# A change to a kernel

A Trainium2 kernel in raw Bass. Each change is traced through the code before it is run; then its result is given, and at the end why.

## The inputs

From the reference program:

~~~python
kernel_name = 'mk_perceiver_d1_seqx_r2_a02c39'
~~~

The reference program's inputs, by name, type and shape:

~~~text
x: float32 [32, 32, 512]
ctx_1024: float32 [32, 257, 512]
mask_BxS2_bf1: bool [32, 257]
L0_xattn_Wq: float32 [512, 512]
L0_xattn_bq: float32 [512]
L0_xattn_Wkv: float32 [512, 1024]
L0_xattn_bkv: float32 [1024]
L0_xattn_Wo: float32 [512, 512]
L0_xattn_bo: float32 [512]
L0_attn_c_attn_kernel: float32 [1536, 512]
L0_attn_c_attn_bias: float32 [1536]
L0_attn_c_proj_kernel: float32 [512, 512]
L0_attn_c_proj_bias: float32 [512]
L0_ffn_gate_w: float32 [8, 512]
L0_ffn_gate_b: float32 [8]
L0_ffn_expert_w: float32 [8, 512, 512]
L0_ffn_expert_b: float32 [8, 512]
~~~

## The kernel

This version passes the check below. Parts that the changes do not touch are left out, as marked.

~~~python
from contextlib import ExitStack
import numpy as np
import concourse.bass as bass
from concourse import mybir
F32 = mybir.dt.float32
F32R = mybir.dt.float32r
U8 = mybir.dt.uint8
U32 = mybir.dt.uint32
ALU = mybir.AluOpType
ACT = mybir.ActivationFunctionType
AX = mybir.AxisListType
P = 128
B, S, D, LK = 32, 32, 512, 257
H, HD = 16, 32
KC = D // P
G = H // 4
TILES = B * S // P
BT = P // S
NE = 8
LKP = LK + 1
EPS = 1e-5
X_SCALE = 64.0 ** -0.5
BLOW = 8.0
A_SCALE = float(np.float32(1.0) / np.sqrt(np.float32(HD)))
WK, WQ, WV, WO, AQ, AK, AV, AP_, E0 = range(9)
SLOT = (0, 1, 2, 3, 1, 0, 2, 3)
R_BQ, R_BV, R_BO, R_AQ, R_AK, R_AV, R_AP = range(7)
C_ID = 0
C_COSK = C_ID + P
C_SINK = C_COSK + LKP
C_COSQ = C_SINK + LKP
C_SINQ = C_COSQ + HD // 2
C_HMX = C_SINQ + HD // 2
C_HMS = C_HMX + 4
C_CAUSAL = C_HMS + 4
C_EYE = C_CAUSAL + S
C_SAME = C_EYE + S
C_ALL = C_SAME + P
def constants():
    inv = (1.0 / 10000.0 ** (np.arange(0, HD, 2, dtype=np.float32) / np.float32(HD))).astype(np.float32)
    def angles(n):
        pos = np.float32(10.0) * (np.arange(n, dtype=np.float32) / np.float32(n))
        return (pos[:, None] * inv).astype(np.float32).astype(np.float64)
# ... lines 44 to 58 left out
def perceiver(nc, x_in, ctx_in, ctx_last_in, mask_in, w_in, bias_in, bias_cols_in, gate_w_in, gate_b_in,
              expert_b_in, const_in, out):
    with ExitStack() as top:
        def sem(name):
            return top.enter_context(nc.semaphore(name))
        def sbuf(stack, name, shape, dt=F32):
            return stack.enter_context(nc.sbuf_tensor(name, shape, dt))
# ... lines 66 to 68 left out
        whi = [sbuf(top, f"whi{i}", [P, KC, D], F32R) for i in range(4)]
        wlo = [sbuf(top, f"wlo{i}", [P, KC, D], F32R) for i in range(4)]
        wraw = [sbuf(top, f"wraw{i}", [P, KC, D]) for i in range(2)]
# ... lines 72 to 81 left out
        bank = [top.enter_context(nc.psum_tensor(f"bank{i}", [P, 512], F32)) for i in range(4)]
        quad = top.enter_context(nc.psum_tensor("quad", [P, 4, 512], F32))
# ... lines 84 to 87 left out
        s_whi, s_wlo = sem("weight_hi_done"), sem("weight_lo_done")
# ... lines 89 to 93 left out
        def mm3(pe, psum, ahi, alo, bhi, blo, chunks=KC, before=None):
            for c in range(chunks):
                if before is not None:
                    before(c)
                pe.matmul(psum, ahi(c), bhi(c), start=(c == 0), stop=False)
                pe.matmul(psum, ahi(c), blo(c), start=False, stop=False)
                last = pe.matmul(psum, alo(c), bhi(c), start=False, stop=(c == chunks - 1))
            return last
        def raw_count(n):
            return 16 * (n // 2 + n % 2)
        def ln_dve_stats(dve, n, xt):
            dve.bn_stats(stats[:], xt).then_inc(s_stats, 1)
            dve.wait_ge(s_stats, n + 1)
            dve.memset(tick[:, G:G + 1], 0.0)
            dve.bn_aggr(mv[:], stats[:]).then_inc(s_mv, 1)
            dve.wait_ge(s_mv, n + 1)
            dve.tensor_scalar(vareps[:], mv[:, 1:2], EPS, None, ALU.add).then_inc(s_var, 1)
        def ln_pool(pool, n):
            pool.wait_ge(s_var, n + 1)
            pool.tensor_tensor(rstd[:], vareps[:], neghalf[:], ALU.pow).then_inc(s_rstd, 1)
        with ExitStack() as ph:
            def sb(name, shape, dt=F32):
                return sbuf(ph, name, shape, dt)
# ... lines 117 to 172 left out
            def _(sp):
                def weight(n):
                    if n == WK + 2:
                        sp.wait_ge(s_wklo, KC)
                    elif n > WK + 2:
                        sp.wait_ge(s_wlo, n - 2)
                    sp.dma_start(wraw[n % 2][:], w_in[n]).then_inc(s_wraw[n % 2], 16)
                def ctx(b, j):
                    sp.dma_start(craw[j % 2][:], ctx_in[b]).then_inc(s_ctx[j % 2], 16)
                ctx(0, 0)
                for c in range(KC):
                    sp.dma_start(wraw[0][:, c, :], w_in[WK][:, c, :]).then_inc(s_wk[c], 16)
                sp.dma_start(x[:, 0, :], x_in[0:P, :]).then_inc(s_x0, 16)
                sp.dma_start(const[:], const_in).then_inc(s_const, 16)
# ... lines 187 to 197 left out
                def step(t, j, last):
                    b = t * BT + j
                    if not (last and j >= BT - 2):
                        sp.wait_ge(s_clo, b + 1)
                        ctx(b + 2, j)
                def body(t, last=False):
                    for j in range(BT):
                        step(t, j, last)
# ... lines 206 to 219 left out
            def _(pool):
                pool.memset(neghalf[:], -0.5).then_inc(s_zero, 1)
                def k_sin(b):
                    pool.wait_ge(s_kev, (b + 1) * 4)
                    if not (isinstance(b, int) and b == 0):
                        pool.wait_ge(s_kr, b)
                    pool.tensor_tensor(ksin[:], kb[:], sink, ALU.mult).then_inc(s_ksin, 1)
                def p_last(b):
                    pool.wait_ge(s_norm, (b + 1) * G)
                    if not (isinstance(b, int) and b == 0):
                        pool.wait_ge(s_last, b)
                    pool.tensor_tensor(pdiag[:], pr[:, :, LK - 1].unsqueeze(2).to_broadcast([P, G, S]), eye,
                                       ALU.mult).then_inc(s_pdiag, 1)
                def q_blocks(b, t, j):
                    pool.wait_ge(s_qt, t + 1)
                    if not (isinstance(b, int) and b < 2):
                        pool.wait_ge(s_sc, (b - 1) * G)
                    q = qt[:, :, j * S:(j + 1) * S].unsqueeze(2).to_broadcast([P, G, 4, S])
                    pool.tensor_tensor(qbd[j % 2][:].rearrange("p g (h q) -> p g h q", h=4), q, hmx,
                                       ALU.mult).then_inc(s_qbd, 1)
# ... lines 240 to 243 left out
                def wo_lo():
                    pool.wait_ge(s_whi, WO)
                    pool.wait_ge(s_wlo, WO - 1)
                    pool.tensor_tensor(wlo[WO][:], wraw[WO % 2][:], whi[WO][:].bitcast(F32),
                                       ALU.subtract).then_inc(s_wlo, 1)
                def body(t, last=False):
                    for j in range(BT):
                        if not (last and j == BT - 1):
                            if j < BT - 1:
                                q_blocks(t * BT + j + 1, t, j + 1)
                            else:
                                q_blocks(t * BT + BT, t + 1, 0)
                            k_sin(t * BT + j + 1)
                        p_last(t * BT + j)
                        if j == 0:
                            ln_pool(pool, t + 1)
                        if j == 0 and isinstance(t, int) and t == 0:
                            wo_lo()
# ... lines 262 to 267 left out
            def _(act):
                def w_hi(n):
                    act.wait_ge(s_wraw[n % 2], raw_count(n))
                    act.activation(whi[SLOT[n]][:], wraw[n % 2][:], ACT.Copy).then_inc(s_whi, 1)
                def ctx_hi_at(t, j2):
                    b = t * BT + j2
                    act.wait_ge(s_ctx[j2 % 2], (t * 2 + j2 // 2 + 1) * 16)
                    if not (isinstance(b, int) and b < 2):
                        act.wait_ge(s_proj, (b - 1) * 6)
                    act.activation(chi[j2 % 2][:], craw[j2 % 2][:], ACT.Copy).then_inc(s_chi, 1)
                def k_evac(b, m):
                    act.wait_ge(s_proj, b * 6 + m + 1)
                    if m == 0 and not (isinstance(b, int) and b == 0):
                        act.wait_ge(s_kcos, b)
                        act.wait_ge(s_ksin, b)
                    act.activation(kb[:, m, :], proj[m % 3][:, 0:LKP], ACT.Identity,
                                   bias=bias_cols[:, m:m + 1]).then_inc(s_kev, 1)
                def exp(b, g):
                    n = b * G + g
                    act.wait_ge(s_sm, n + 1)
                    if not (isinstance(b, int) and b == 0):
                        act.wait_ge(s_ptp, n - G + 1)
                        if g == 0:
                            act.wait_ge(s_pdiag, b)
                    act.activation(pr[:, g, 0:LK], sm[g % 2][:], ACT.Exp, bias=nmax[:, g:g + 1], scale=-1.0,
                                   accum_out=rsum[:, g:g + 1]).then_inc(s_exp, 1)
                def pt_evac(b, g):
                    n = b * G + g
                    act.wait_ge(s_ptp, n + 1)
                    if not (isinstance(b, int) and n < 2):
                        act.wait_ge(s_av, n - 1)
                    act.activation(pt[g % 2][:], ptp[:, 0:2 * P], ACT.Copy).then_inc(s_pt, 1)
                def o_hi(b, t, j):
                    act.wait_ge(s_osum, b + 1)
                    if j == 0 and not (isinstance(t, int) and t == 0):
                        act.wait_ge(s_wo, t)
                    act.activation(othi[:, :, j * S:(j + 1) * S], osum[:], ACT.Copy).then_inc(s_ohi, 1)
                def mask_bias(b, j):
                    if not (isinstance(b, int) and b < 2):
                        act.wait_ge(s_sm, (b - 1) * G)
                    act.activation(mb[j % 2][:], maskb8[:, b, :], ACT.Copy, bias=-3e38, scale=3e38).then_inc(s_mb, 1)
                def xt_hi(t):
                    act.wait_ge(s_xtp, t + 1)
                    if not (isinstance(t, int) and t == 0):
                        act.wait_ge(s_qmm, t)
                    act.activation(xthi[:], extra.rearrange("p (c n) -> p c n", c=KC), ACT.Copy).then_inc(s_xthi, 1)
                def qt_evac(t):
                    act.wait_ge(s_qtp, t + 1)
                    if not (isinstance(t, int) and t == 0):
                        act.wait_ge(s_qbd, t * BT)
                    act.activation(qt[:], extra.rearrange("p (g n) -> p g n", g=G), ACT.Copy).then_inc(s_qt, 1)
                ctx_hi_at(0, 0)
                for c in range(KC):
                    act.wait_ge(s_wk[c], 16)
                    act.activation(whi[WK][:, c, :], wraw[0][:, c, :], ACT.Copy).then_inc(s_wkhi, 1)
                act.wait_ge(s_biask, 16)
                k_evac(0, 0)
# ... lines 325 to 329 left out
                act.activation(chi[1][:, :, 0:B], craw[1][:, :, 0:B], ACT.Copy).then_inc(s_clhi, 1)
                w_hi(WV)
                act.wait_ge(s_vl, 1)
                ctx_hi_at(0, 1)
                w_hi(WO)
                qt_evac(0)
                act.wait_ge(s_maskin, 16)
                mask_bias(0, 0)
                def body(t, last=False):
                    for j in range(BT):
                        b = t * BT + j
                        more = not (last and j == BT - 1)
                        if more:
                            k_evac(b + 1, 0)
                        if j == 3 and not last:
                            qt_evac(t + 1)
                        if j == 1:
                            xt_hi(t + 1)
                        exp(b, 0)
                        if not (j == 0 and isinstance(t, int) and t == 0):
                            o_hi(b - 1, t if j > 0 else t - 1, (j + BT - 1) % BT)
                        if more:
                            k_evac(b + 1, 1)
                        exp(b, 1)
                        if more:
                            k_evac(b + 1, 2)
                        pt_evac(b, 0)
                        exp(b, 2)
                        if more:
                            k_evac(b + 1, 3)
                            mask_bias(b + 1, j + 1)
                        pt_evac(b, 1)
                        exp(b, 3)
                        if not (last and j >= BT - 2):
                            ctx_hi_at(t, j + 2)
                        pt_evac(b, 2)
                        pt_evac(b, 3)
                        if last and j == 0:
                            act.wait_ge(s_qmm, TILES)
                            w_hi(AQ)
                        if last and j == 2:
                            act.wait_ge(s_proj, B * 6)
                            w_hi(AK)
                            w_hi(AV)
                body(0)
                with act.Fori(1, TILES - 1) as t:
                    body(t)
                body(TILES - 1, last=True)
                o_hi(B - 1, TILES - 1, BT - 1)
            @block.vector
            def _(dve):
                def w_lo(n):
                    dve.wait_ge(s_whi, n)
                    dve.tensor_tensor(wlo[SLOT[n]][:], wraw[n % 2][:], whi[SLOT[n]][:].bitcast(F32),
                                      ALU.subtract).then_inc(s_wlo, 1)
                def ctx_lo(b, j):
                    dve.wait_ge(s_chi, b + 1)
                    dve.tensor_tensor(clo[j % 2][:], craw[j % 2][:], chi[j % 2][:].bitcast(F32),
                                      ALU.subtract).then_inc(s_clo, 1)
                def ln(t, xt):
                    ln_dve_stats(dve, t, xt)
                    dve.wait_ge(s_rstd, t + 1)
                    if not (isinstance(t, int) and t == 0):
                        dve.wait_ge(s_xtp, t)
                    dve.tensor_scalar(xn[:], xt, mv[:, 0:1], rstd[:, 0:1], ALU.subtract,
                                      ALU.mult).then_inc(s_xn, 1)
                def xt_lo(t):
                    dve.wait_ge(s_xthi, t + 1)
                    dve.tensor_tensor(xtlo[:], extra.rearrange("p (c n) -> p c n", c=KC), xthi[:].bitcast(F32),
                                      ALU.subtract).then_inc(s_xtlo, 1)
                def q_rope(t):
                    dve.wait_ge(s_qmm, t + 1)
# ... lines 402 to 415 left out
                def k_cos(b):
                    dve.wait_ge(s_kev, (b + 1) * 4)
                    dve.tensor_tensor(kcos[:], kb[:], cosk, ALU.mult).then_inc(s_kcos, 1)
# ... lines 419 to 429 left out
                def v_evac(b, j, c):
                    dve.wait_ge(s_proj, b * 6 + 4 + c + 1)
                    if c == 0 and not (isinstance(b, int) and b < 2):
                        dve.wait_ge(s_av, (b - 1) * G)
                    dve.tensor_tensor(v[j % 2][:, c, :], proj[(4 + c) % 3][:], bias[:, R_BV, :],
                                      ALU.add).then_inc(s_vev, 1)
                def masked(b, j, g):
                    n = b * G + g
                    dve.wait_ge(s_sc, n + 1)
                    if g == 0:
                        dve.wait_ge(s_mb, b + 1)
                    if not (isinstance(b, int) and n < 2):
                        dve.wait_ge(s_exp, n - 1)
                    dve.memset(tick[:, g:g + 1], 0.0)
                    dve.tensor_tensor_reduce(sm[g % 2][:], score[g % 2][:, 0:LK], mb[j % 2][:], -BLOW, 3.4e38,
                                             ALU.add, ALU.min, nmax[:, g:g + 1]).then_inc(s_sm, 1)
                def norm(b, g):
                    n = b * G + g
                    dve.wait_ge(s_exp, n + 1)
                    dve.reciprocal(rinv[:, g:g + 1], rsum[:, g:g + 1]).then_inc(s_rinv, 1)
                    dve.wait_ge(s_rinv, n + 1)
                    dve.tensor_scalar(pr[:, g, 0:LK], pr[:, g, 0:LK], rinv[:, g:g + 1], None,
                                      ALU.mult).then_inc(s_norm, 1)
                def o_sum(b):
                    dve.wait_ge(s_last, b + 1)
                    dve.tensor_tensor(olast[:], plast.rearrange("p (g q) -> p g q", g=G),
                                      vlast[:, :, b].unsqueeze(2).to_broadcast([P, G, S]), ALU.mult).then_inc(s_olast, 1)
                    dve.wait_ge(s_olast, b + 1)
                    dve.tensor_tensor(osum[:], av.rearrange("p (g q) -> p g q", g=G), olast[:], ALU.add).then_inc(s_osum, 1)
                def o_lo(b, j):
                    dve.wait_ge(s_ohi, b + 1)
                    dve.tensor_tensor(otlo[:, :, j * S:(j + 1) * S], osum[:],
                                      othi[:, :, j * S:(j + 1) * S].bitcast(F32), ALU.subtract).then_inc(s_olo, 1)
                def add_out(t):
                    dve.wait_ge(s_wo, t + 1)
                    dve.tensor_tensor(x[:, t, :], extra, x[:, t, :], ALU.add).then_inc(s_xwo, 1)
                    dve.wait_ge(s_xwo, t + 1)
                    dve.tensor_tensor(x[:, t, :], x[:, t, :], bias[:, R_BO, :], ALU.add).then_inc(s_xb, 1)
                ctx_lo(0, 0)
                for c in range(KC):
                    dve.wait_ge(s_wkhi, c + 1)
                    dve.tensor_tensor(wlo[WK][:, c, :], wraw[0][:, c, :], whi[WK][:, c, :].bitcast(F32),
                                      ALU.subtract).then_inc(s_wklo, 1)
                dve.wait_ge(s_x0, 16)
                dve.wait_ge(s_zero, 1)
# ... lines 475 to 480 left out
                dve.tensor_tensor(clo[1][:, :, 0:B], craw[1][:, :, 0:B], chi[1][:, :, 0:B].bitcast(F32),
                                  ALU.subtract).then_inc(s_cllo, 1)
                w_lo(WV)
                dve.wait_ge(s_bias, 16)
# ... lines 485 to 494 left out
                def body(t, first=False, last=False):
                    for j in range(BT):
                        b = t * BT + j
                        more = not (last and j == BT - 1)
                        if j == 1:
                            xt_lo(t + 1)
                        masked(b, j, 0)
                        if not (first and j == 0):
                            o_sum(b - 1)
                        masked(b, j, 1)
                        if not (first and j == 0):
                            o_lo(b - 1, (j + BT - 1) % BT)
                        norm(b, 0)
                        masked(b, j, 2)
                        norm(b, 1)
                        if j == 0 and not first:
                            add_out(t - 1)
                        masked(b, j, 3)
                        norm(b, 2)
                        if more:
                            k_cos(b + 1)
                        norm(b, 3)
                        if more:
                            k_rotate(b + 1, j + 1)
                            v_evac(b + 1, j + 1, 0)
                        if not (last and j >= BT - 2):
                            ctx_lo(b + 2, j)
                        if j == 0:
                            ln(t + 1, x[:, 0 if last else t + 1, :])
                        if j == 2 and not last:
                            q_rope(t + 1)
                        if more:
                            v_evac(b + 1, j + 1, 1)
                        if last and j == 0:
                            w_lo(AQ)
                        if last and j == 2:
                            w_lo(AK)
                            w_lo(AV)
                        if last and j == 3:
                            ln(TILES + 1, x[:, 1, :])
                body(0, first=True)
                with dve.Fori(1, TILES - 1) as t:
                    body(t)
                body(TILES - 1, last=True)
                o_sum(B - 1)
                o_lo(B - 1, BT - 1)
                add_out(TILES - 1)
            @block.tensor
            def _(pe):
                def xn_transposed(t):
                    pe.wait_ge(s_xn, t + 1)
                    if not (isinstance(t, int) and t == 0):
                        pe.wait_ge(s_qt, t)
                    if not (isinstance(t, int) and t <= 1):
                        pe.wait_ge(s_xwo, t - 1)
                    for c in range(KC):
                        last = pe.transpose(extra[:, c * P:(c + 1) * P], xn[:, c * P:(c + 1) * P], ident)
                    last.then_inc(s_xtp, 1)
                def q_product(t):
                    pe.wait_ge(s_xtlo, t + 1)
                    mm3(pe, extra, lambda c: xthi[:, c, :], lambda c: xtlo[:, c, :],
                        lambda c: whi[WQ][:, c, :], lambda c: wlo[WQ][:, c, :]).then_inc(s_qmm, 1)
                def q_transposed(t):
                    pe.wait_ge(s_qr, t + 1)
                    for g in range(G):
                        last = pe.transpose(extra[:, g * P:(g + 1) * P], qr[:, g, :], ident)
                    last.then_inc(s_qtp, 1)
                def wk_chunk(c):
                    pe.wait_ge(s_wklo, c + 1)
                def k_product(b, j, m):
# ... lines 565 to 573 left out
                    mm3(pe, proj[m % 3][:, 0:LKP],
                        lambda c: whi[WK][:, c, m * P:(m + 1) * P], lambda c: wlo[WK][:, c, m * P:(m + 1) * P],
                        lambda c: chi[j % 2][:, c, :], lambda c: clo[j % 2][:, c, :],
                        before=wk_chunk if isinstance(b, int) and b == 0 and m == 0 else None).then_inc(s_proj, 1)
                def v_product(b, j, u, part):
                    psum = proj[(4 + u) % 3][:]
                    if part == 0:
                        pe.wait_ge(s_kev, b * 4 + 2 + u)
                    for c in (0, 1) if part == 0 else (2, 3):
                        hi, lo = (a[j % 2][:, c, u * P:(u + 1) * P] for a in (chi, clo))
                        pe.matmul(psum, hi, whi[WV][:, c, :], start=(c == 0), stop=False)
                        pe.matmul(psum, hi, wlo[WV][:, c, :], start=False, stop=False)
                        last = pe.matmul(psum, lo, whi[WV][:, c, :], start=False, stop=(c == KC - 1))
                    if part == 1:
                        last.then_inc(s_proj, 1)
                def scores(b, j, g):
                    n = b * G + g
                    if g == 0:
                        pe.wait_ge(s_kr, b + 1)
                        pe.wait_ge(s_qbd, b + 1)
                    if not (isinstance(b, int) and n < 2):
                        pe.wait_ge(s_sm, n - 1)
                    pe.matmul(score[g % 2][:, 0:LK], qbd[j % 2][:, g, :], kr[j % 2][:, g, 0:LK],
                              start=True, stop=True).then_inc(s_sc, 1)
                def probs_transposed(b, g):
                    n = b * G + g
                    pe.wait_ge(s_norm, n + 1)
                    if not (isinstance(b, int) and n == 0):
                        pe.wait_ge(s_pt, n)
                    for c in range(2):
                        last = pe.transpose(ptp[:, c * P:(c + 1) * P], pr[:, g, c * P:(c + 1) * P], ident)
                    last.then_inc(s_ptp, 1)
                def attend(b, t, j, g):
                    n = b * G + g
                    pe.wait_ge(s_pt, n + 1)
                    if g == 0:
                        pe.wait_ge(s_vev, b * 2 + 2)
                        if not (isinstance(b, int) and b == 0):
                            pe.wait_ge(s_osum, b)
                    for c in range(2):
                        for h in range(4):
                            cols = slice(h * HD, h * HD + HD)
                            last = pe.matmul(av[cols, g * S:(g + 1) * S],
                                             v[j % 2][:, c, g * P + h * HD:g * P + h * HD + HD],
                                             pt[g % 2][:, c * P + h * S:c * P + h * S + S], start=(c == 0), stop=(c == 1))
                    last.then_inc(s_av, 1)
                def last_spread(b):
                    pe.wait_ge(s_pdiag, b + 1)
                    pe.matmul(plast, const[:, C_SAME:C_SAME + P], pdiag[:].rearrange("p g q -> p (g q)"),
                              start=True, stop=True).then_inc(s_last, 1)
                def self_product(u):
                    if u == 0:
                        pe.wait_ge(s_xtlo, TILES + 1)
                    pe.wait_ge(s_wlo, AQ + u)
                    if u == 0:
                        pe.wait_ge(s_kev, B * 4)
                    else:
                        pe.wait_ge(s_vev, B * 2 - 2 + u)
                    w = SLOT[AQ + u]
                    mm3(pe, bank[u][:], lambda c: xthi[:, c, :], lambda c: xtlo[:, c, :],
                        lambda c: whi[w][:, c, :], lambda c: wlo[w][:, c, :]).then_inc((s_qp, s_kp, s_vp)[u], 1)
                def out_product(t):
                    pe.wait_ge(s_olo, t * BT + BT)
                    if isinstance(t, int) and t == TILES - 1:
                        pe.wait_ge(s_xtlo, TILES + 1)
                    else:
                        pe.wait_ge(s_qt, t + 2)
                    pe.wait_ge(s_wlo, WO)
                    mm3(pe, extra, lambda c: othi[:, c, :], lambda c: otlo[:, c, :],
                        lambda c: whi[WO][:, c, :], lambda c: wlo[WO][:, c, :]).then_inc(s_wo, 1)
                for m in range(4):
                    k_product(0, 0, m)
                pe.wait_ge(s_const, 16)
                xn_transposed(0)
                pe.wait_ge(s_wlo, WQ)
                q_product(0)
                pe.wait_ge(s_wlo, WV)
                pe.wait_ge(s_cllo, 1)
                for g in range(G):
# ... lines 653 to 662 left out
                def body(t, first=False, last=False):
                    for j in range(BT):
                        b = t * BT + j
                        more = not (last and j == BT - 1)
                        if more:
                            k_product(b + 1, j + 1, 0)
                        scores(b, j, 0)
                        if not (first and j == 0):
                            last_spread(b - 1)
                        if j == 1:
                            xn_transposed(t + 1)
                        if j == 3 and not last:
                            q_transposed(t + 1)
                        if more:
                            k_product(b + 1, j + 1, 1)
                        scores(b, j, 1)
                        if more:
                            k_product(b + 1, j + 1, 2)
                        else:
                            self_product(0)
                        probs_transposed(b, 0)
                        if j == 0 and not first:
                            out_product(t - 1)
                        scores(b, j, 2)
                        if more:
                            k_product(b + 1, j + 1, 3)
                        probs_transposed(b, 1)
                        scores(b, j, 3)
                        if more:
                            v_product(b + 1, j + 1, 0, 0)
                        else:
                            self_product(1)
                        attend(b, t, j, 0)
                        if more:
                            v_product(b + 1, j + 1, 0, 1)
                        probs_transposed(b, 2)
                        attend(b, t, j, 1)
                        if more:
                            v_product(b + 1, j + 1, 1, 0)
                        else:
                            self_product(2)
                        probs_transposed(b, 3)
                        attend(b, t, j, 2)
                        if more:
                            v_product(b + 1, j + 1, 1, 1)
                        if j == 1 and not last:
                            q_product(t + 1)
                        attend(b, t, j, 3)
                body(0, first=True)
                with pe.Fori(1, TILES - 1) as t:
                    body(t)
                body(TILES - 1, last=True)
                last_spread(B - 1)
                out_product(TILES - 1)
        with ExitStack() as ph:
            def sb(name, shape, dt=F32):
                return sbuf(ph, name, shape, dt)
            bias = [craw[r // 2][:].rearrange("p c n -> p (c n)")[:, r % 2 * D:(r % 2 + 1) * D] for r in range(4)]
            qkv = [sb(f"{n}_self", [P, D]) for n in "qkv"]
            qt = sb("qt2", [P, H, S])
            kt = sb("kt2", [P, H, S])
            kbd = sb("kbd", [P, H, P])
            pbd = sb("pbd", [P, H, P])
            sm = sb("sm2", [P, G * BT, S])
            smax = sb("smax2", [P, G * BT])
            ssum = sb("ssum2", [P, G * BT])
            sinv = sb("sinv2", [P, G * BT])
            othi = sb("othi2", [P, G, P], F32R)
            otlo = sb("otlo2", [P, G, P], F32R)
# ... lines 732 to 740 left out
            gate_b = sb("gate_b", [P, NE])
# ... lines 742 to 772 left out
            def over_k(a):
                return a.unsqueeze(2).to_broadcast([P, G * BT, S])
            def first(t):
                return isinstance(t, int) and t == 0
            ring = [bank[i][:] for i in range(4)] + [quad[:, i, :] for i in range(4)]
# ... lines 778 to 780 left out
            def _(sp):
                sp.dma_start(gate_w[:], gate_w_in).then_inc(s_gw, 16)
                sp.dma_start(gate_b[:], gate_b_in.unsqueeze(0).partition_broadcast(P)).then_inc(s_gb, 16)
                sp.dma_start(expert_b[:], expert_b_in).then_inc(s_eb, 16)
                def weight(n, slot):
                    sp.wait_ge(s_wlo, n - 2)
                    sp.dma_start(wraw[slot][:], w_in[n]).then_inc(s_wraw[slot], 16)
                with sp.Fori(0, NE // 2) as i:
                    for s in range(2):
# ... lines 790 to 795 left out
            def _(pool):
                pool.iota(iota[:], [[1, NE]], base=0, channel_multiplier=0,
                          allow_small_or_imprecise_dtypes=True).then_inc(s_iota, 1)
                def less_max(t):
                    pool.wait_ge(s_max, t + 1)
                    pool.tensor_tensor(sm[:], sm[:], over_k(smax[:]), ALU.subtract).then_inc(s_msub, 1)
                def norm(t):
                    pool.wait_ge(s_sinv, t + 1)
                    pool.tensor_tensor(sm[:], sm[:], over_k(sinv[:]), ALU.mult).then_inc(s_norm, 1)
                def ffn_ln(t):
                    pool.wait_ge(s_var3, t + 1)
                    pool.tensor_tensor(rstd3[:], vareps3[:], neghalf[:], ALU.pow).then_inc(s_rstd3, 1)
                def proj_bias(t):
                    pool.wait_ge(s_xn, TILES + t + 1)
                    pool.tensor_tensor(x[:, t, :], x[:, t, :], bias[R_AP - R_AQ], ALU.add).then_inc(s_xpb, 1)
                def body(t, depth=2, last=False):
                    if depth >= 1:
                        norm(t - 1)
                    if depth >= 2:
                        ffn_ln(t - 2)
                    if depth >= 1 and not last:
                        ln_pool(pool, TILES + t + 1)
                    proj_bias(t)
                    less_max(t)
                pool.wait_ge(s_whi, AP_)
                pool.wait_ge(s_wlo, AP_ - 1)
                pool.tensor_tensor(wlo[SLOT[AP_]][:], wraw[AP_ % 2][:], whi[SLOT[AP_]][:].bitcast(F32),
                                   ALU.subtract).then_inc(s_wlo, 1)
                pool.wait_ge(s_bias2, 32)
                body(0, depth=0)
                body(1, depth=1)
                with pool.Fori(2, TILES - 1) as t:
                    body(t)
                body(TILES - 1, last=True)
                norm(TILES - 1)
                ffn_ln(TILES - 2)
                ffn_ln(TILES - 1)
            @block.scalar
            def _(act):
                def w_hi(n, slot, raw, uses):
                    act.wait_ge(s_wraw[raw], uses)
                    act.activation(whi[slot][:], wraw[raw][:], ACT.Copy).then_inc(s_whi, 1)
                def xt_hi(t):
                    act.wait_ge(s_xtp, TILES + t + 1)
                    act.wait_ge(s_vp, t)
                    act.activation(xthi[:], b_xt.rearrange("p (c n) -> p c n", c=KC), ACT.Copy).then_inc(s_xthi, 1)
                def blocks(dst, src):
                    for b in range(BT):
                        last = act.activation(dst[:].rearrange("p h (b n) -> p h b n", b=BT)[:, :, b, :], src, ACT.Copy,
                                              scale=const[:, C_HMS + b:C_HMS + b + 1])
                    return last
                def k_blocks(t):
                    act.wait_ge(s_kt, t + 1)
                    if not first(t):
                        act.wait_ge(s_sc, t)
                    blocks(kbd, kt[:]).then_inc(s_kbd, 1)
                def p_blocks(t):
                    act.wait_ge(s_ptp, t + 1)
                    if not first(t):
                        act.wait_ge(s_av, t)
                    blocks(pbd, b_xt.rearrange("p (h q) -> p h q", h=H)).then_inc(s_pbd, 1)
                def exp(t):
                    act.wait_ge(s_msub, t + 1)
                    act.activation(sm[:], sm[:], ACT.Exp, scale=A_SCALE).then_inc(s_exp, 1)
                def o_hi(t):
                    act.wait_ge(s_av, t + 1)
                    if not first(t):
                        act.wait_ge(s_cp, t)
                    act.activation(othi[:], b_av.rearrange("p (g n) -> p g n", g=G), ACT.Copy).then_inc(s_ohi, 1)
                def x3_hi(t):
                    act.wait_ge(s_ntp, t + 1)
                    if not first(t):
                        act.wait_ge(s_lgp, t)
                    act.activation(x3t[:], b_x3.rearrange("p (c n) -> p c n", c=KC), ACT.Copy).then_inc(s_x3t, 1)
                    cols = bass.ds(t * P, P)
                    act.activation(x3hi[:, :, cols], b_x3.rearrange("p (c n) -> p c n", c=KC),
                                   ACT.Copy).then_inc(s_x3hi, 1)
                w_hi(AP_, SLOT[AP_], 1, raw_count(AP_))
                def body(t, depth=2, last=False):
                    if depth >= 1:
                        exp(t - 1)
                        p_blocks(t - 1)
                    if depth == 0:
                        xt_hi(t + 1)
                    k_blocks(t)
                    if depth >= 1:
                        o_hi(t - 1)
                    if depth >= 1 and not last:
                        xt_hi(t + 1)
                    if depth >= 2:
                        x3_hi(t - 2)
                body(0, depth=0)
                body(1, depth=1)
                with act.Fori(2, TILES - 1) as t:
                    body(t)
                body(TILES - 1, last=True)
                exp(TILES - 1)
                p_blocks(TILES - 1)
                w_hi(E0, 0, 0, raw_count(E0))
                o_hi(TILES - 1)
                x3_hi(TILES - 2)
                w_hi(E0 + 1, 1, 1, raw_count(E0 + 1))
                x3_hi(TILES - 1)
                act.wait_ge(s_gst, 1)
# ... lines 900 to 903 left out
                def pair(i):
                    for s in range(2):
                        act.wait_ge(s_mm, (i * 2 + s + 2) * TILES)
                        w_hi(E0 + i * 2 + 2 + s, s, s, i * 16 + raw_count(E0 + 2 + s))
                with act.Fori(0, NE // 2 - 1) as i:
                    pair(i)
            @block.vector
            def _(dve):
                def w_lo(n, slot, raw):
                    dve.wait_ge(s_whi, n)
                    dve.tensor_tensor(wlo[slot][:], wraw[raw][:], whi[slot][:].bitcast(F32),
                                      ALU.subtract).then_inc(s_wlo, 1)
                def ln_apply(t):
                    dve.wait_ge(s_rstd, TILES + t + 1)
                    dve.wait_ge(s_xtp, TILES + t)
                    dve.tensor_scalar(xn[:], x[:, t, :], mv[:, 0:1], rstd[:, 0:1], ALU.subtract,
                                      ALU.mult).then_inc(s_xn, 1)
                def ffn_ln_stats(t):
                    dve.wait_ge(s_xo, t + 1)
                    dve.memset(tick[:, 0:1], 0.0)
                    dve.bn_stats(stats3[:], x[:, t, :]).then_inc(s_stats3, 1)
                    dve.wait_ge(s_stats3, t + 1)
                    dve.memset(tick[:, 1:2], 0.0)
                    dve.bn_aggr(mv3[:], stats3[:]).then_inc(s_mv3, 1)
                    dve.wait_ge(s_mv3, t + 1)
                    dve.tensor_scalar(vareps3[:], mv3[:, 1:2], EPS, None, ALU.add).then_inc(s_var3, 1)
                def ffn_ln_apply(t):
                    dve.wait_ge(s_rstd3, t + 1)
                    if not first(t):
                        dve.wait_ge(s_ntp, t)
                    dve.tensor_scalar(xn3[:], x[:, t, :], mv3[:, 0:1], rstd3[:, 0:1], ALU.subtract,
                                      ALU.mult).then_inc(s_xn3, 1)
                def xt_lo(t):
                    dve.wait_ge(s_xthi, TILES + t + 1)
                    dve.tensor_tensor(xtlo[:], b_xt.rearrange("p (c n) -> p c n", c=KC), xthi[:].bitcast(F32),
                                      ALU.subtract).then_inc(s_xtlo, 1)
                def evac(t, u):
                    dve.wait_ge((s_qp, s_kp, s_vp)[u], t + 1)
                    if not first(t):
                        dve.wait_ge((s_qt, s_kt, s_av)[u], t)
                    dve.tensor_tensor(qkv[u][:], (b_q, b_k, b_v)[u], bias[u],
                                      ALU.add).then_inc((s_qsb, s_ksb, s_vsb)[u], 1)
                def q_by_batch(t):
                    dve.wait_ge(s_qsb, t + 1)
                    if not first(t):
                        dve.wait_ge(s_sc, t)
                    dve.transpose(qt[:].rearrange("p h q -> p (h q)"), qkv[0][:]).then_inc(s_qt, 1)
                def k_by_batch(t):
                    dve.wait_ge(s_ksb, t + 1)
                    if not first(t):
                        dve.wait_ge(s_kbd, t)
                    dve.transpose(kt[:].rearrange("p h k -> p (h k)"), qkv[1][:]).then_inc(s_kt, 1)
                def mask_and_max(t):
                    dve.wait_ge(s_sc, t + 1)
                    if not first(t):
                        dve.wait_ge(s_ptp, t)
                    dve.tensor_tensor(sm[:], b_score.rearrange("p (a k) -> p a k", k=S), causal,
                                      ALU.add).then_inc(s_causal, 1)
                    dve.wait_ge(s_causal, t + 1)
                    dve.tensor_reduce(smax[:], sm[:], AX.X, ALU.max).then_inc(s_max, 1)
                def inverse_sum(t):
                    dve.wait_ge(s_exp, t + 1)
                    dve.tensor_reduce(ssum[:], sm[:], AX.X, ALU.add).then_inc(s_sum, 1)
                    dve.wait_ge(s_sum, t + 1)
                    dve.reciprocal(sinv[:], ssum[:]).then_inc(s_sinv, 1)
                def o_lo(t):
                    dve.wait_ge(s_ohi, t + 1)
                    dve.tensor_tensor(otlo[:], b_av.rearrange("p (g n) -> p g n", g=G), othi[:].bitcast(F32),
                                      ALU.subtract).then_inc(s_olo, 1)
                def add_out(t):
                    dve.wait_ge(s_cp, t + 1)
                    dve.wait_ge(s_xpb, t + 1)
                    dve.tensor_tensor(x[:, t, :], b_cp, x[:, t, :], ALU.add).then_inc(s_xo, 1)
                def x3_lo(t):
                    dve.wait_ge(s_x3hi, t + 1)
                    cols = bass.ds(t * P, P)
                    dve.tensor_tensor(x3lo[:, :, cols], b_x3.rearrange("p (c n) -> p c n", c=KC),
                                      x3hi[:, :, cols].bitcast(F32), ALU.subtract).then_inc(s_x3lo, 1)
                def logits_evac(t):
                    dve.wait_ge(s_lgp, t + 1)
                    dve.tensor_tensor(logits[:, t, :], b_x3[:, 0:NE], gate_b[:], ALU.add).then_inc(s_lg, 1)
                dve.wait_ge(s_bias2, 32)
                dve.wait_ge(s_gb, 16)
                def body(t, depth=2, last=False):
                    if depth >= 2:
                        add_out(t - 2)
                    if depth >= 1:
                        inverse_sum(t - 1)
                    if depth >= 2:
                        ffn_ln_stats(t - 2)
                    if depth >= 3:
                        logits_evac(t - 3)
                    evac(t, 0)
                    q_by_batch(t)
                    if depth >= 2:
                        ffn_ln_apply(t - 2)
                    if depth >= 1 and not last:
                        ln_dve_stats(dve, TILES + t + 1, x[:, t + 1, :])
                    evac(t, 1)
                    k_by_batch(t)
                    if depth >= 1 and not last:
                        ln_apply(t + 1)
                    evac(t, 2)
                    if depth >= 1:
                        o_lo(t - 1)
                    if depth == 0:
                        xt_lo(t + 1)
                    mask_and_max(t)
                    if depth >= 1 and not last:
                        xt_lo(t + 1)
                    if depth >= 2:
                        x3_lo(t - 2)
                body(0, depth=0)
                body(1, depth=1)
                body(2, depth=2)
                with dve.Fori(3, TILES - 1) as t:
                    body(t, depth=3)
                body(TILES - 1, depth=3, last=True)
                T = TILES - 1
                inverse_sum(T)
                add_out(T - 1)
                ffn_ln_stats(T - 1)
                logits_evac(T - 2)
                ffn_ln_apply(T - 1)
                w_lo(E0, 0, 0)
                o_lo(T)
                x3_lo(T - 1)
                logits_evac(T - 1)
                add_out(T)
                ffn_ln_stats(T)
                ffn_ln_apply(T)
                w_lo(E0 + 1, 1, 1)
                x3_lo(T)
                logits_evac(T)
# ... lines 1038 to 1040 left out
                dve.wait_ge(s_top, TILES)
                dve.tensor_tensor(gap[:], top8[:, :, 1], top8[:, :, 0], ALU.subtract).then_inc(s_gst, 1)
                for t in range(TILES):
                    dve.max_index(idx8[:, t, :], top8[:, t, :], logits[:, t, :]).then_inc(s_idx, 1)
# ... lines 1045 to 1067 left out
                def add_expert(e, t):
                    dve.wait_ge(s_mm, e * TILES + TILES + t + 1)
                    dve.wait_ge(s_acc, e * TILES + t + 1)
                    dve.scalar_tensor_tensor(x[:, t, :], ring[t], gates[:, t, bass.ds(e, 1)], x[:, t, :], ALU.mult,
                                             ALU.add).then_inc(s_acc, 1)
                def pair(i, last=False):
                    for s in range(2):
                        for t in range(TILES):
                            add_expert(i * 2 + s, t)
                        if not last:
                            w_lo(E0 + i * 2 + 2 + s, s, s)
# ... lines 1079 to 1082 left out
            def _(pe):
                def four_transposes(dst, src):
                    for c in range(KC):
                        last = pe.transpose(dst[:, c * P:(c + 1) * P], src[:, c * P:(c + 1) * P], ident)
                    return last
                def xn_transposed(t):
                    pe.wait_ge(s_xn, TILES + t + 1)
                    if not (isinstance(t, int) and t <= 1):
                        pe.wait_ge(s_pbd, t - 1)
                    four_transposes(b_xt, xn).then_inc(s_xtp, 1)
                def qkv_product(t, u):
                    if u == 0:
                        pe.wait_ge(s_xtlo, TILES + t + 1)
                    pe.wait_ge((s_qsb, s_ksb, s_vsb)[u], t)
                    w = SLOT[AQ + u]
                    mm3(pe, (b_q, b_k, b_v)[u], lambda c: xthi[:, c, :], lambda c: xtlo[:, c, :],
                        lambda c: whi[w][:, c, :], lambda c: wlo[w][:, c, :]).then_inc((s_qp, s_kp, s_vp)[u], 1)
                def scores(t):
                    pe.wait_ge(s_kbd, t + 1)
                    pe.wait_ge(s_qt, t + 1)
                    if not first(t):
                        pe.wait_ge(s_causal, t)
                    for h in range(H):
                        rows, cols = slice(h % 4 * S, h % 4 * S + S), slice(h // 4 * P, h // 4 * P + P)
                        last = pe.matmul(b_score[rows, cols], qt[:, h, :], kbd[:, h, :], start=True, stop=True)
                    last.then_inc(s_sc, 1)
                def probs_transposed(t):
                    pe.wait_ge(s_norm, t + 1)
                    four_transposes(b_xt, sm[:].rearrange("p a k -> p (a k)")).then_inc(s_ptp, 1)
                def attend(t):
                    pe.wait_ge(s_pbd, t + 1)
                    pe.wait_ge(s_vsb, t + 1)
                    if not first(t):
                        pe.wait_ge(s_olo, t)
                    for h in range(H):
                        rows, cols = slice(h % 4 * HD, h % 4 * HD + HD), slice(h // 4 * P, h // 4 * P + P)
                        last = pe.matmul(b_av[rows, cols], qkv[2][:, h * HD:(h + 1) * HD], pbd[:, h, :],
                                         start=True, stop=True)
                    last.then_inc(s_av, 1)
                def out_product(t):
                    pe.wait_ge(s_olo, t + 1)
                    if first(t):
                        pe.wait_ge(s_wlo, AP_)
                    else:
                        pe.wait_ge(s_xo, t)
                    mm3(pe, b_cp, lambda c: othi[:, c, :], lambda c: otlo[:, c, :],
                        lambda c: whi[3][:, c, :], lambda c: wlo[3][:, c, :]).then_inc(s_cp, 1)
                def x3_transposed(t):
                    pe.wait_ge(s_xn3, t + 1)
                    if not first(t):
                        pe.wait_ge(s_lg, t)
                    four_transposes(b_x3, xn3).then_inc(s_ntp, 1)
# ... lines 1135 to 1143 left out
                def body(t, depth=2, last=False):
                    qkv_product(t, 0)
                    if depth >= 2:
                        probs_transposed(t - 1)
                    qkv_product(t, 1)
                    if depth == 1:
                        scores(t - 1)
                    qkv_product(t, 2)
                    if depth == 1:
                        probs_transposed(t - 1)
                    attend(t - 1)
                    scores(t)
                    if not last:
                        xn_transposed(t + 1)
                    if depth >= 2:
                        x3_transposed(t - 2)
                    out_product(t - 1)
                    if depth >= 2:
                        gate_logits(t - 2)
# ... lines 1163 to 1168 left out
                T = TILES - 1
# ... lines 1170 to 1184 left out
                def pair(i):
                    for s in range(2):
                        pe.wait_ge(s_wlo, i * 2 + E0 + s)
                        for t in range(TILES):
                            pe.wait_ge(s_acc, (i * 2 + s) * TILES + t + 1)
                            cols = slice(t * P, (t + 1) * P)
                            mm3(pe, ring[t], lambda c: x3hi[:, c, cols], lambda c: x3lo[:, c, cols],
                                lambda c: whi[s][:, c, :], lambda c: wlo[s][:, c, :]).then_inc(s_mm, 1)
                with pe.Fori(0, NE // 2) as i:
                    pair(i)
def kernel(**inputs):
# ... lines 1196 to 1200 left out
    def chunks(w):
        return w.reshape(KC, P, -1).transpose(1, 0, 2)
    def even_odd(w):
        return w.reshape(-1, H, HD // 2, 2).transpose(0, 3, 1, 2).reshape(w.shape)
# ... lines 1205 to 1228 left out
    args = [nc.dram_tensor(k, v.shape, _mybir.dt.from_np(v.dtype), kind="ExternalInput").ap() for k, v in arrays.items()]
    out = nc.dram_tensor("out_dram", [B * S, D], _mybir.dt.float32, kind="ExternalOutput").ap()
# ... lines 1231 to 1234 left out
~~~

## The check

Each version is built for the chip and then run in the instruction-level simulator with its race detector on. The run must end, and the outputs must be finite and agree with the reference within bounds. A version can fail by a data race, a semaphore race, a deadlock, NaN or inf, wrong values, a read of memory that it has not written, or a refusal by the build. The simulator fills memory that was never written with NaN and refuses most reads of bytes that still belong to an earlier tile.

## Change 1, to the kernel above

~~~diff
--- before.py
+++ after.py
@@ -351,6 +351,9 @@
                         if more:
                             k_evac(b + 1, 1)
                         exp(b, 1)
+                        if last and j == 3:
+                            act.wait_ge(s_proj, B * 6)
+                            w_hi(AV)
                         if more:
                             k_evac(b + 1, 2)
                         pt_evac(b, 0)
@@ -360,6 +363,9 @@
                             mask_bias(b + 1, j + 1)
                         pt_evac(b, 1)
                         exp(b, 3)
+                        if last and j == 2:
+                            act.wait_ge(s_proj, B * 6 - 2)
+                            w_hi(AK)
                         if not (last and j >= BT - 2):
                             ctx_hi_at(t, j + 2)
                         pt_evac(b, 2)
@@ -367,10 +373,6 @@
                         if last and j == 0:
                             act.wait_ge(s_qmm, TILES)
                             w_hi(AQ)
-                        if last and j == 2:
-                            act.wait_ge(s_proj, B * 6)
-                            w_hi(AK)
-                            w_hi(AV)
                 body(0)
                 with act.Fori(1, TILES - 1) as t:
                     body(t)
@@ -507,6 +509,8 @@
                         norm(b, 0)
                         masked(b, j, 2)
                         norm(b, 1)
+                        if last and j == 3:
+                            w_lo(AV)
                         if j == 0 and not first:
                             add_out(t - 1)
                         masked(b, j, 3)
@@ -529,7 +533,6 @@
                             w_lo(AQ)
                         if last and j == 2:
                             w_lo(AK)
-                            w_lo(AV)
                         if last and j == 3:
                             ln(TILES + 1, x[:, 1, :])
                 body(0, first=True)
@@ -699,8 +702,6 @@
                         attend(b, t, j, 1)
                         if more:
                             v_product(b + 1, j + 1, 1, 0)
-                        else:
-                            self_product(2)
                         probs_transposed(b, 3)
                         attend(b, t, j, 2)
                         if more:
@@ -713,6 +714,7 @@
                     body(t)
                 body(TILES - 1, last=True)
                 last_spread(B - 1)
+                self_product(2)
                 out_product(TILES - 1)
         with ExitStack() as ph:
             def sb(name, shape, dt=F32):
@@ -808,6 +810,11 @@
                 def proj_bias(t):
                     pool.wait_ge(s_xn, TILES + t + 1)
                     pool.tensor_tensor(x[:, t, :], x[:, t, :], bias[R_AP - R_AQ], ALU.add).then_inc(s_xpb, 1)
+                def proj_lo():
+                    pool.wait_ge(s_whi, AP_)
+                    pool.wait_ge(s_wlo, AP_ - 1)
+                    pool.tensor_tensor(wlo[SLOT[AP_]][:], wraw[AP_ % 2][:], whi[SLOT[AP_]][:].bitcast(F32),
+                                       ALU.subtract).then_inc(s_wlo, 1)
                 def body(t, depth=2, last=False):
                     if depth >= 1:
                         norm(t - 1)
@@ -816,11 +823,9 @@
                     if depth >= 1 and not last:
                         ln_pool(pool, TILES + t + 1)
                     proj_bias(t)
+                    if depth == 0:
+                        proj_lo()
                     less_max(t)
-                pool.wait_ge(s_whi, AP_)
-                pool.wait_ge(s_wlo, AP_ - 1)
-                pool.tensor_tensor(wlo[SLOT[AP_]][:], wraw[AP_ % 2][:], whi[SLOT[AP_]][:].bitcast(F32),
-                                   ALU.subtract).then_inc(s_wlo, 1)
                 pool.wait_ge(s_bias2, 32)
                 body(0, depth=0)
                 body(1, depth=1)
@@ -870,7 +875,6 @@
                     cols = bass.ds(t * P, P)
                     act.activation(x3hi[:, :, cols], b_x3.rearrange("p (c n) -> p c n", c=KC),
                                    ACT.Copy).then_inc(s_x3hi, 1)
-                w_hi(AP_, SLOT[AP_], 1, raw_count(AP_))
                 def body(t, depth=2, last=False):
                     if depth >= 1:
                         exp(t - 1)
@@ -878,6 +882,8 @@
                     if depth == 0:
                         xt_hi(t + 1)
                     k_blocks(t)
+                    if depth == 0:
+                        w_hi(AP_, SLOT[AP_], 1, raw_count(AP_))
                     if depth >= 1:
                         o_hi(t - 1)
                     if depth >= 1 and not last:
@@ -983,7 +989,6 @@
                     dve.wait_ge(s_lgp, t + 1)
                     dve.tensor_tensor(logits[:, t, :], b_x3[:, 0:NE], gate_b[:], ALU.add).then_inc(s_lg, 1)
                 dve.wait_ge(s_bias2, 32)
-                dve.wait_ge(s_gb, 16)
                 def body(t, depth=2, last=False):
                     if depth >= 2:
                         add_out(t - 2)
@@ -1016,6 +1021,7 @@
                 body(0, depth=0)
                 body(1, depth=1)
                 body(2, depth=2)
+                dve.wait_ge(s_gb, 16)
                 with dve.Fori(3, TILES - 1) as t:
                     body(t, depth=3)
                 body(TILES - 1, depth=3, last=True)
~~~

### Trace

1. The hunks, in order.
 - Scalar, phase 1, last tile, j == 3: after `exp(b, 1)`, a wait `s_proj >= B * 6` and `w_hi(AV)` (whi[2], wraw[0], s_whi).
 - Scalar, last tile, j == 2: after `exp(b, 3)`, a wait `s_proj >= B * 6 - 2` and `w_hi(AK)` (whi[0], wraw[1]). The old pair at the end of j == 2 goes.
 - Vector: `w_lo(AV)` moves from the end of j == 2 to j == 3 after `norm(b, 1)` (wlo[2], s_wlo).
 - Tensor: `self_product(2)` moves from j == 3 of the last tile to after `last_spread(B - 1)` (bank[2], s_vp).
 - Pool, phase 2: the AP_ low part becomes `proj_lo()`, called in `body(0)` between `proj_bias(0)` and `less_max(0)` (wlo[3], s_wlo).
 - Scalar, phase 2: `w_hi(AP_...)` moves behind `k_blocks(0)` (whi[3], s_whi).
 - Vector, phase 2: the `s_gb` wait moves from before `body(0)` to after `body(2)`.

2. Numbers. AQ=4, AK=5, AV=6, AP_=7, E0=8; SLOT gives AQ 1, AK 0, AV 2, AP_ 3. s_whi skips WK, so after `w_hi(n)` it stands at n. s_wlo likewise: WQ 1, WV 2, WO 3 (Pool), AQ 4, AK 5, AV 6, AP_ 7. raw_count: 5 -> 48, 6 -> 48, 7 -> 64, 8 -> 64. s_proj grows by 6 per batch: four k products, then two v products.

3. Does `s_proj >= 190` protect whi[0]? `B * 6 - 2` = 190 = 31*6 + 4. The printed tensor body runs `k_product(b + 1, ...)` 0 to 3 and then the v products, so 190 means the four k products of batch 31 are complete. The Trainium skill states that matmuls complete in program order, so the count identifies them. Those are the last readers of WK's slot 0. The v products still outstanding read whi[2] and wlo[2] only.

4. Can Scalar hang there? At j == 2, b = 30, it has already run `k_evac(31, 3)`, whose wait is 31*6 + 3 + 1 = 190, so the new wait is met on arrival. Then `w_hi(AK)` needs s_wraw[1] at 48. `weight(5)` waits for s_wlo at 3, the WO part that Pool makes in tile 0. The sync engine's place for that issue is in left-out lines, but the old code needed it within the same j, before any later `step`; the last tile's steps wait only on s_clo of batches 28 and 29.

5. `w_lo(AK)` stays at the end of j == 2 on Vector and waits s_whi >= 5. Scalar gets there after `exp(30, 3)`, which needs `masked(30, 3)`, earlier on Vector. Its write to wlo[0] follows s_whi 5, which follows s_proj 190. No cycle.

6. `w_hi(AV)` at j == 3, b = 31. `exp(31, 1)` needs `masked(31, 1)`, which needs `scores(31, 1)`. On Tensor that follows `v_product(31, 3, 1, 1)` of the j == 2 trip, so s_proj is already 192. Writing whi[2] then meets no v product. The raw weight: `weight(6)` waits s_wlo >= 4, AQ's low part, done on Vector at j == 0. In the old code Scalar needed this DMA before AK's low part existed, so it cannot depend on s_wlo 5.

7. Vector's `w_lo(AV)` waits s_whi >= 6 after `norm(31, 1)`. That norm waits for `exp(31, 1)`, and the very next thing Scalar does is `w_hi(AV)`, which asks nothing later of Vector. Could Scalar be held by `pt_evac(31, 0)` first? It now stands behind `w_hi(AV)`, so no. wlo[2]'s old readers are covered by the 192 count. Its neighbours, `norm(31, 1)` and `masked(31, 3)`, share no bytes with it.

8. Raw buffers: `weight(7)` refills wraw[1] at s_wlo >= 5, after AK's read. E0 refills wraw[0] at s_wlo >= 6, which still means AV's low part is complete. E0 cannot raise s_wraw[0] before AV's wait for 48 is met, and AP_ cannot raise s_wraw[1] before AK's.

9. `self_product(2)` at the tail waits s_wlo >= 6 and s_vev >= 64. Vector reaches both without anything from behind that point: `v_evac(31, 3, 1)` at j == 2, `w_lo(AV)` at j == 3. Then `out_product(7)` follows, and Vector's `add_out(7)` waits s_wo 8. Vector's `o_sum(31)` needs s_last 32 from `last_spread(31)`, ahead of the product. No cycle forms.

10. Are its operands still alive? xthi and xtlo were last written by `xt_hi(8)` and `xt_lo(8)` at j == 1 of the last tile. The next writer is phase 2's `xt_hi(1)`, which has `act.wait_ge(s_vp, t)`, so s_vp >= 1, exactly this product's increment; `xt_lo(1)` follows s_xthi. bank[2]'s last evacuation is s_vev 64. Its next reader `evac(0, 2)` waits s_vp >= 1. The bank aliases of proj are in unseen lines; the waits in `self_product` are unchanged and the move is only later.

11. Phase 2, Scalar `body(0)`: `xt_hi(1)` (s_xtp 10), `k_blocks(0)` (s_kt 1), `w_hi(AP_)`. s_kt comes from Vector's `evac(0, 1)` and `k_by_batch(0)`, which wait on products of phase 1 and s_bias2. Vector's later `xt_lo(1)` needs s_xthi, given before `k_blocks(0)`. So `w_hi(AP_)` is reached. whi[3] was read by `out_product(7)`; s_xtp 10 comes from `xn_transposed(1)`, a phase 2 transpose behind it on the tensor queue, so that write is ordered.

12. Pool: `proj_bias(0)` now runs before the AP_ part, so it is earlier. It waits s_xn >= 9, the apply that read x[:, 0, :], and the s_bias2 wait still precedes it. `proj_lo` waits s_whi 7 and s_wlo 6, then `less_max(0)`. Does anything before s_whi 7 need `less_max(0)`? Scalar's `exp(0)` does, but it stands in `body(1)`, behind `w_hi(AP_)`. Tensor's `out_product(0)` waits s_wlo >= 7, behind `probs_transposed(0)`; Pool gets to both in order.

13. Two engines raise s_wlo, so the order of 7 and 8 matters. Vector's `w_lo(E0)` comes after `add_out(0)`, whose s_cp follows `out_product(0)` and thus s_wlo 7. The order stands. Sync's `weight(9)` waits 7, so wraw[1] is refilled only after `proj_lo` read it.

14. s_gb: gate_b is read only by `logits_evac`, called at depth >= 3. Bodies 0, 1 and 2 pass depths 0, 1, 2, and the wait sits right before the loop that starts at t = 3. The later drain calls follow it.

15. No new buffer or operand form appears: the Pool subtract and Scalar copies are the same instructions on SBUF. Unseen lines (the sync tail, the start of phase 2 on Tensor) leave a small doubt about where DMAs are issued. The riskiest access is the early overwrite of whi[0] by AK, closed by `act.wait_ge(s_proj, B * 6 - 2)`, with xthi under the late `self_product(2)` next, closed by `act.wait_ge(s_vp, t)`. The forecast is that the version will pass.

Verdict before the run: it passes the check (chance of passing: 90 in 100).

### Result

The version passed the check.

## Why change 1 passed

A near version failed with a data race:

~~~text
RaceCondition: Single-core race (core 0)
READ(gate_b) without proper synchronization with prior op WRITE(gate_b) that updates gate_b_in to 16, but this READ only waited on gate_b_in >= 0. The prior op is SDMA packets on HWDGE queue of SP (qSPDynamicHW) engines 0,1,2,3,4,5,6,7,8,9,10,11,12,13,14,15 (#59 on engine 0).
Prior Instruction I-3986 :  SP DMACopy out=[dt.float32@gate_b_set:[[8, 128], [1, 8]]] in=[dt.float32@gate_b_dram_set:[[0, 128], [1, 8]]] queue=qSPDynamicHW mode=Copy oob_is_err=True cce_op=AluOpType.bypass single_packet=False ant_dge_precooked=True  update:S[gate_b_in]+=16
[cut]
~~~

From that version to this one:

~~~diff
--- before.py
+++ after.py
@@ -988,6 +988,4 @@
                 def logits_evac(t):
                     dve.wait_ge(s_lgp, t + 1)
-                    if first(t):
-                        dve.wait_ge(s_gb, 16)
                     dve.tensor_tensor(logits[:, t, :], b_x3[:, 0:NE], gate_b[:], ALU.add).then_inc(s_lg, 1)
                 dve.wait_ge(s_bias2, 32)
@@ -1024,4 +1022,5 @@
                 body(1, depth=1)
                 body(2, depth=2)
+                dve.wait_ge(s_gb, 16)
                 with dve.Fori(3, TILES - 1) as t:
                     body(t, depth=3)
~~~

The riskiest spot is the moved wait on `s_gb`. Vector is the only printed reader of `gate_b`, in `logits_evac`, and a DMA on the sync queue writes it. The passing version has `dve.wait_ge(s_gb, 16)` between `body(2, depth=2)` and `dve.Fori(3, TILES - 1)`. Bodies 0 to 2 have depth below 3, so no `logits_evac` precedes it; Vector's program order covers every later call.

The near version put the wait inside `logits_evac` under `if first(t):`. `first` is `isinstance(t, int) and t == 0`. The call for tile 0 is `logits_evac(t - 3)` inside the loop, where `t` is a run-time loop variable, so the test is false when the program is built. The other calls pass 4 (`last` body), 5, 6 and 7. The wait is therefore never emitted. The message agrees: the read of `gate_b` "only waited on gate_b_in >= 0" while the DMA "updates gate_b_in to 16".

The deciding rule comes from the code and the message: a Python test on a loop variable decides at build time. The Trainium skill adds that only the full 16 means the data landed.

The early overwrite of `whi[0]` is kept right by `act.wait_ge(s_proj, B * 6 - 2)`: 190 is 31*6 + 4, all of batch 31's k products.

On a chip. No chip run of this version is shown, and a pass in the simulator leaves that open.

The trace in hindsight. Step 14 decided the point the near version broke: the wait stands before the first depth-3 body. Steps 3 and 10 closed the other two risky accesses.

Step 6 has one false reason: "In the old code Scalar needed this DMA before AK's low part existed". There `w_lo(AK)` on Vector needed only s_whi 5, given by `w_hi(AK)` ahead of `w_hi(AV)`, so it could finish while Scalar waited for the AV data. The printed line that helps is `sp.wait_ge(s_wlo, n - 2)`, which is 4 for AV.

Steps 4, 6, 10, 11 and 15 rested partly on left-out lines: the sync engine's issue places, the bank aliases and the start of phase 2 on Tensor. The pass settles those doubts for the simulator.

To carry over. When a wait is moved or put under a test on a tile index, check which calls pass a Python integer and which a loop variable, and confirm that the wait is really emitted ahead of the first read on that engine.
